# A change to a kernel

A Trainium2 kernel in raw Bass. Each change is traced through the code before it is run; then its result is given, and at the end why.

## The inputs

From the reference program:

~~~python
kernel_name = 'mk_decoder_postln_d1_seqx_r8_1fe567'
~~~

The reference program's inputs, by name, type and shape:

~~~text
x: float32 [32, 128, 128]
ctx_1024: float32 [32, 128, 128]
fside_BxS2_0: float32 [32, 128]
L0_attn_ln0_w: float32 [128]
L0_attn_ln0_b: float32 [128]
L0_attn_ln1_w: float32 [4, 128]
L0_attn_ln1_b: float32 [4, 128]
L0_attn_ln2_w: float32 [4, 128]
L0_attn_ln2_b: float32 [4, 128]
L0_attn_time_decay: float32 [4, 128]
L0_attn_time_first: float32 [4, 128]
L0_attn_tmk: float32 [4, 128]
L0_attn_tmv: float32 [4, 128]
L0_attn_tmr: float32 [4, 128]
L0_attn_Wk: float32 [4, 128, 128]
L0_attn_Wv: float32 [4, 128, 128]
L0_attn_Wr: float32 [4, 128, 128]
L0_attn_Wo: float32 [4, 128, 128]
L0_attn_cmk: float32 [4, 128]
L0_attn_cmr: float32 [4, 128]
L0_attn_Wck: float32 [4, 512, 128]
L0_attn_Wcv: float32 [4, 128, 512]
L0_attn_Wcr: float32 [4, 128, 128]
L0_xattn_Wq: float32 [128, 128]
L0_xattn_Wk: float32 [128, 128]
L0_xattn_Wv: float32 [128, 128]
L0_xattn_Wo: float32 [128, 128]
L0_ffn_router_W: float32 [2, 128, 6]
L0_ffn_router_b: float32 [2, 6]
L0_ffn_gate_bias: float32 [2, 6]
L0_ffn_exp_Wup: float32 [6, 128, 128]
L0_ffn_exp_bup: float32 [6, 128]
L0_ffn_exp_Wg: float32 [6, 128, 128]
L0_ffn_exp_bg: float32 [6, 128]
L0_ffn_exp_Wdown: float32 [6, 128, 128]
L0_ffn_exp_bdown: float32 [6, 128]
L0_ffn_share_Wup: float32 [128, 256]
L0_ffn_share_bup: float32 [256]
L0_ffn_share_Wg: float32 [128, 128]
L0_ffn_share_bg: float32 [128]
L0_ffn_share_Wdown: float32 [128, 128]
L0_ffn_share_bdown: float32 [128]
L0_ffn_norm_w: float32 [2, 128]
~~~

## The kernel

This version passes the check below. Parts that the changes do not touch are left out, as marked.

~~~python
from contextlib import ExitStack
import concourse.bass as bass
from concourse import mybir
P = 128
LAYERS = 4
ROWS = 4
N = ROWS * P
PAD = P + 1
STREAMS = 2
HEADS = 16
HEAD = P // HEADS
GROUPS = HEADS // 4
SPAN = P // 4
WINDOWS = 4 * (SPAN + HEAD)
EXPERTS = 6
SHARED = 2
ROUNDS = 2
FF = 4
EPS = 1e-5
RMS_EPS = 1e-6
FAR = -1e38
TOP = 40.0
F32 = mybir.dt.float32
F32R = mybir.dt.float32r
ALU = mybir.AluOpType
ACT = mybir.ActivationFunctionType
AX = mybir.AxisListType
VEC = {name: 4 * n for n, name in enumerate(
    ["ln1_w", "ln1_b", "ln2_w", "ln2_b", "decay", "first", "tmk", "tmv", "tmr", "cmk", "cmr"])}
VEC_BUP, VEC_SBUP, VEC_BG, VEC_SBG, VEC_N = 44, 50, 52, 58, 59
WR, WK, WV, WO, WCR, WCK, WCV, LAYER_W = 0, 1, 2, 3, 4, 5, 9, 13
UNITS = SHARED + EXPERTS
ROW_LN0W, ROW_LN0B, ROW_NORM, ROW_RB, ROW_GB = 0, P, 2 * P, 4 * P, 4 * P + ROUNDS * EXPERTS
ROW_N = ROW_GB + ROUNDS * EXPERTS
WROWS = 2 * EXPERTS + SHARED
SIGNALS = [
# ... lines 37 to 45 left out
ADDED = dict(
# ... lines 47 to 59 left out
def past(name, p):
    return ADDED[name] * p
def network(nc, xs, ctxT, biasT, bias_rows, wl, wx, we, wrout, vec, rows, bdown, const, dup, out):
    PAIRS = out.shape[0] // (ROWS * STREAMS)
    with ExitStack() as ctx:
        def sb(name, shape, dt=F32):
            return ctx.enter_context(nc.sbuf_tensor(name, shape, dt))
        def per_stream(name, shape, dt=F32):
            return [sb(f"{name}{s}", shape, dt) for s in range(STREAMS)]
        W = sb("W", [P, LAYERS * LAYER_W, P])
        WXO = sb("WXO", [P, P])
        WXH = sb("WXH", [P, 3, P])
        WE = sb("WE", [P, UNITS * 3, P])
        WROUT = sb("WROUT", [P, ROUNDS * EXPERTS])
        VECS = sb("VECS", [P, VEC_N])
        ROWB = sb("ROWB", [P, ROW_N])
        BDOWN = sb("BDOWN", [WROWS, P])
        CONST = sb("CONST", [P, P + 64])
        IDENT = CONST[:, 0:P]
        LOWER = CONST[:, P:P + EXPERTS * EXPERTS]
        PART = CONST[:, P + 36:P + 37]
        NEGEYE = CONST[:, P + 48:P + 48 + GROUPS]
        PLACE = sb("PLACE", [P, 4])
        ONES2 = sb("ONES2", [P, P], F32R)
        WSEL = sb("WSEL", [WROWS, EXPERTS], F32R)
        NEGW = sb("NEGW", [P, LAYERS])
        ZTOP = sb("ZTOP", [P, LAYERS])
        WPAD = sb("WPAD", [P, LAYERS, ROWS * PAD])
        HALF = sb("HALF", [P, ROWS])
        REST = sb("REST", [P, 5 * LAYERS])
        WREST = sb("WREST", [P, LAYERS, 4, P])
# ... lines 91 to 96 left out
        xn = per_stream("xn", [P, ROWS, P])
        hp = per_stream("hp", [P, ROWS, PAD])
        dh = per_stream("dh", [P, ROWS, P])
        mr = per_stream("mr", [P, N])
        mk = per_stream("mk", [P, N])
        mv = per_stream("mv", [P, N])
        sr = per_stream("sr", [P, N])
        kp = per_stream("kp", [P, ROWS, PAD])
        pp = per_stream("pp", [P, ROWS, PAD])
        aa = per_stream("aa", [P, ROWS, PAD])
        cc = per_stream("cc", [P, ROWS, PAD])
        cv = per_stream("cv", [P, ROWS, PAD])
        sa = per_stream("sa", [P, ROWS, PAD])
        sbb = per_stream("sbb", [P, ROWS, PAD])
        num = per_stream("num", [P, ROWS, P])
        kf = per_stream("kf", [P, FF, N])
        WX = kf[0][:, 0, 0:3 * P].rearrange("p (i c) -> p i c", i=3)
        stats = per_stream("stats", [P, ROWS, 6])
        mvar = per_stream("mvar", [P, ROWS, 2])
        veps = per_stream("veps", [P, ROWS])
        rstd = per_stream("rstd", [P, ROWS])
        msq = per_stream("msq", [P, ROWS])
        ctxs = per_stream("ctxs", [P, N])
        hi = per_stream("hi", [P, N], F32R)
        lo = per_stream("lo", [P, N], F32R)
        qn = per_stream("qn", [P, N])
        km = per_stream("km", [P, 4, N])
        vz = per_stream("vz", [P, ROWS * 4, WINDOWS])
        ow = sb("ow", [P, WINDOWS])
        kbias = per_stream("kbias", [P, ROWS])
        bsp = per_stream("bsp", [P, N], F32R)
        smax = per_stream("smax", [P, 4, 32])
        gt = per_stream("gt", [P, ROWS, EXPERTS])
        bi = per_stream("bi", [P, ROWS, EXPERTS])
        cmp1 = per_stream("cmp1", [P, ROWS, EXPERTS * EXPERTS])
        cmp2 = per_stream("cmp2", [P, ROWS, EXPERTS * EXPERTS])
        rank = per_stream("rank", [P, ROWS, EXPERTS])
        gmax = per_stream("gmax", [P, ROWS])
        wts = per_stream("wts", [P, ROWS, WROWS])
        whi = per_stream("whi", [P, ROWS, EXPERTS], F32R)
        ps = [ctx.enter_context(nc.psum_tensor(f"ps{s}", [P, 4, N], F32)) for s in range(STREAMS)]
        def inner(t):
            return t[:, :, 1:PAD]
        def before(t):
            return t[:, :, 0:P]
        def flat(t):
            return t[:, :, :].rearrange("p b t -> p (b t)")
        ee = den = dh
        zz = [inner(t) for t in pp]
        bhi = lo
        wT = [t[0:WROWS, :] for t in hi]
        xa = xn
        first_xn = [inner(t) for t in sa]
        xT = mr
        probs = kf
        x1 = [t[:, 2, :].rearrange("p (b t) -> p b t", b=ROWS) for t in kf]
        brow = [t[:, FF - 1, :] for t in kf]
        mT = [t[:, :].rearrange("p (g t) -> p g t", t=P) for t in hi]
        hT = [t[:, :] for t in mk]
        inv = [t[:, :] for t in mv]
        h_e = [[mk[s][:, :], dh[s][:, :, :].rearrange("p b t -> p (b t)")] for s in range(STREAMS)]
        silu_e = [[mv[s][:, :], num[s][:, :, :].rearrange("p b t -> p (b t)")] for s in range(STREAMS)]
        t_e = [[sr[s][:, :], kf[s][:, 0, :]] for s in range(STREAMS)]
        setup = {n: ctx.enter_context(nc.semaphore("set_" + n)) for n in
                 ("loads", "dup_loads", "pads", "consts", "own", "half", "wx", "we", "ones", "rest")}
        w_loaded = [ctx.enter_context(nc.semaphore(f"w_loaded{l}")) for l in range(LAYERS)]
        sig = {n: [ctx.enter_context(nc.semaphore(f"{n}{s}")) for s in range(STREAMS)] for n in SIGNALS}
        dve_own = [ctx.enter_context(nc.semaphore(f"dve_own{s}")) for s in range(STREAMS)]
        used = [q for pair in sig.values() for q in pair] + dve_own
        def slots(p):
            for k in range(1 if p else 0, 2 * LAYERS + 1):
                time_mix = (k % 2, k // 2) if k < 2 * LAYERS else None
                channel_mix = ((k - 1) % 2, (k - 1) // 2) if k else None
                yield time_mix, channel_mix
        def load_x(sp, s, first):
            sp.dma_start(x0[s][:, :, :], xs[first:first + ROWS, :, :].rearrange("b t c -> t b c")).then_inc(
                sig["x_loaded"][s], 16)
        steps = [0, 0]
        def done(s, ins):
            ins.then_inc(dve_own[s], 1)
            steps[s] += 1
            return steps[s]
        def ahead_stats(dve, s, src):
            for b in range(ROWS):
                n = done(s, nc.vector.bn_stats(next_stats[s][:, b, :], src[s][:, b, :]))
            dve.wait_ge(dve_own[s], n)
            for b in range(ROWS):
                n = done(s, nc.vector.bn_aggr(next_mvar[s][:, b, :], next_stats[s][:, b, :]))
            dve.wait_ge(dve_own[s], n)
            nc.vector.tensor_scalar(next_veps[s][:, :], next_mvar[s][:, :, 1], EPS, None, ALU.add).then_inc(
                sig["next_var"][s], 1)
        def ahead_norm(dve, s, nth=1):
            dve.wait_ge(sig["next_rstd"][s], nth)
            for b in range(ROWS):
                n = done(s, nc.vector.tensor_scalar(x1[s][:, b, :], x0[s][:, b, :], next_mvar[s][:, b, 0:1],
                                                    next_rstd[s][:, b:b + 1], ALU.subtract, ALU.mult))
            dve.wait_ge(dve_own[s], n)
            row = ROWB[:, ROW_LN0W:ROW_LN0W + P].unsqueeze(1).broadcast_to([P, ROWS, P])
            n = done(s, nc.vector.tensor_tensor(x1[s], x1[s], row, ALU.mult))
            dve.wait_ge(dve_own[s], n)
            row = ROWB[:, ROW_LN0B:ROW_LN0B + P].unsqueeze(1).broadcast_to([P, ROWS, P])
            n = done(s, nc.vector.tensor_tensor(x1[s], x1[s], row, ALU.add))
            dve.wait_ge(dve_own[s], n)
        def ahead_root(pool, s, nth):
            pool.wait_ge(sig["next_var"][s], nth)
            nc.gpsimd.tensor_tensor(next_rstd[s][:, :], next_veps[s][:, :], HALF[:, :], ALU.pow).then_inc(
                sig["next_rstd"][s], 1)
        with nc.Block() as block:
            @block.sync
            def _(sp):
                for s in range(STREAMS):
                    load_x(sp, s, s * ROWS)
                sp.dma_start(VECS[:, :], vec).then_inc(setup["loads"], 16)
                sp.dma_start(ROWB[:, :], rows).then_inc(setup["loads"], 16)
                sp.dma_start(CONST[:, :], const).then_inc(setup["loads"], 16)
                sp.dma_start(BDOWN[:, :], bdown).then_inc(setup["dup_loads"], 16)
                sp.dma_start(WROUT[:, :], wrout).then_inc(setup["dup_loads"], 16)
            @block.scalar
            def _(act):
                for l in range(LAYERS):
                    if l == 1:
                        act.wait_ge(setup["loads"], 16 * 3)
                    act.dma_start(W[:, LAYER_W * l:LAYER_W * (l + 1), :], wl[:, LAYER_W * l:LAYER_W * (l + 1), :]
                                  ).then_inc(w_loaded[l], 16)
                act.dma_start(WX, wx[:, 0:3, :]).then_inc(setup["wx"], 16)
                for g in range(4):
                    act.dma_start(WXO[SPAN * g:SPAN * (g + 1), :],
                                  wx[2 * SPAN * (g % 2):2 * SPAN * (g % 2) + SPAN, 3 + g // 2, :]).then_inc(
                        setup["wx"], 16)
                act.dma_start(WE[:, :, :], we).then_inc(setup["we"], 16)
                nc.scalar.activation(NEGW[:, :], VECS[:, VEC["decay"]:VEC["decay"] + LAYERS], ACT.Exp).then_inc(
                    setup["own"], 1)
                act.wait_ge(setup["rest"], 1)
                for l in range(LAYERS):
                    act.wait_ge(w_loaded[l], 16)
                    for i, (which, name) in enumerate(((WK, "tmk"), (WR, "tmr"), (WV, "tmv"), (WCR, "cmr"))):
                        own, at = W[:, LAYER_W * l + which, :], VEC[name] + l
                        rest = REST[:, at - VEC["tmk"]:at - VEC["tmk"] + 1]
                        nc.scalar.activation(WREST[:, l, i, :], own, ACT.Identity, scale=rest)
                        nc.scalar.activation(own, own, ACT.Identity, scale=VECS[:, at:at + 1])
            @block.vector
            def _(dve):
                nc.vector.memset(HALF[:, :], -0.5).then_inc(setup["half"], 1)
                for s in range(STREAMS):
                    dve.wait_ge(sig["x_loaded"][s], 16)
                    ahead_stats(dve, s, x0)
                dve.wait_ge(setup["loads"], 16 * 3)
                nc.vector.tensor_scalar(REST[:, :], VECS[:, VEC["tmk"]:VEC["tmk"] + 5 * LAYERS], -1.0, 1.0, ALU.mult,
                                        ALU.add).then_inc(setup["rest"], 1)
                for s in range(STREAMS):
                    ahead_norm(dve, s)
                    ahead_stats(dve, s, x1)
                nc.vector.tensor_reduce(PLACE[:, :], IDENT.rearrange("p (a t d) -> p t a d", t=4, d=HEAD), AX.XY,
                                        ALU.add)
                nc.vector.tensor_copy(ONES2[:, :], CONST[:, P + 38:P + 39].broadcast_to([P, P]))
                nc.vector.tensor_copy(WSEL[:, :], CONST[0:WROWS, P + 40:P + 40 + EXPERTS])
                nc.vector.tensor_scalar(ZTOP[:, :], VECS[:, VEC["first"]:VEC["first"] + LAYERS], -1.0, TOP,
                                        ALU.mult, ALU.add)
                for s in range(STREAMS):
                    nc.vector.memset(wts[s][:, :, 2 * EXPERTS:WROWS], 1.0)
                dve.wait_ge(setup["own"], 1)
                dve.wait_ge(setup["pads"], 1)
                for l in range(LAYERS):
                    nc.vector.tensor_scalar(WPAD[:, l, :], WPAD[:, l, :], NEGW[:, l:l + 1], None,
                                            ALU.subtract).then_inc(setup["consts"], 1)
                dve.wait_ge(setup["consts"], LAYERS)
                wp = WPAD[:, :, :].rearrange("p l (b t) -> p (l b) t", t=PAD)
                nc.vector.memset(wp[:, :, 0:1], FAR)
            @block.gpsimd
            def _(pool):
                nc.gpsimd.memset(WPAD[:, :, :], 0.0).then_inc(setup["pads"], 1)
                nc.gpsimd.memset(ow[:, :], 0.0).then_inc(setup["ones"], 1)
                pool.wait_ge(setup["ones"], 1)
                nc.gpsimd.memset(ow[:, :].rearrange("p (t r) -> p t r", t=4)[:, :, 0:HEAD], 1.0)
                pool.wait_ge(setup["wx"], 16 * 5)
                for i in range(3):
                    nc.gpsimd.tensor_copy(WXH[:, i, :].rearrange("p (g t d) -> p g t d", g=4, d=HEAD),
                                          WX[:, i, :].rearrange("p (t g d) -> p g t d", g=4, d=HEAD))
                pool.wait_ge(setup["half"], 1)
                for s in range(STREAMS):
                    ahead_root(pool, s, 1)
                for s in range(STREAMS):
                    nc.gpsimd.memset(hp[s][:, :, 0:1], 0.0)
                    nc.gpsimd.memset(kp[s][:, :, 0:1], FAR)
                    nc.gpsimd.memset(smax[s][:, :, :], 0.0)
                    nc.gpsimd.memset(vz[s][:, :, :], 0.0)
                    for t in (aa, cc, cv):
                        nc.gpsimd.memset(t[s][:, :, 0:1], 0.0)
                for s in range(STREAMS):
                    ahead_root(pool, s, 2)
        nc.all_engine_barrier(sems_to_clear=range(used[0].num, used[-1].num + 1))
        with nc.Block() as block:
            both = range(STREAMS)
            @block.sync
            def _(sp):
                for p in range(PAIRS):
                    for s in both:
                        first = ROWS * (STREAMS * p + s)
                        if p:
                            sp.wait_ge(sig["vT"][s], past("vT", p))
                            sp.wait_ge(sig["probs"][s], past("probs", p))
                        sp.dma_start(ctxs[s][:, :], ctxT[:, first * P:first * P + N]).then_inc(
                            sig["ctx_loaded"][s], 16)
                        sp.dma_start(kbias[s][:, :], biasT[:, first:first + ROWS]).then_inc(
                            sig["bias_loaded"][s], 16)
                    for s in both:
                        first = ROWS * (STREAMS * p + s)
                        sp.wait_ge(sig["cv"][s], past("cv", p + 1))
                        sp.dma_start(brow[s][:, :], bias_rows[:, first * P:first * P + N]).then_inc(
                            sig["bias_loaded"][s], 16)
                    if p < PAIRS - 1:
                        for s in both:
                            sp.wait_ge(sig["var"][s], past("var", p) + 2 * LAYERS)
                            load_x(sp, s, ROWS * (STREAMS * (p + 1) + s))
                    for s in both:
                        first = ROWS * (STREAMS * p + s)
                        sp.wait_ge(sig["xn"][s], past("xn", p + 1))
                        sp.dma_start(out[first:first + ROWS, :, :].rearrange("b t c -> t b c"), xn[s][:, :, :]
                                     ).then_inc(sig["stored"][s], 16)
                for s in both:
                    sp.wait_ge(sig["stored"][s], past("stored", PAIRS))
            @block.gpsimd
            def _(pool):
                for p in range(PAIRS):
                    norms = 2 * LAYERS + 1 + ROUNDS + 1
                    order = []
                    for time_mix, channel_mix in slots(0):
                        order += [part[0] for part in (time_mix, channel_mix) if part]
                    seen = [0, 0]
                    def root(s):
                        seen[s] += 1
                        pool.wait_ge(sig["var"][s], past("var", p) + seen[s])
                        nc.gpsimd.tensor_tensor(rstd[s][:, :], veps[s][:, :], HALF[:, :], ALU.pow).then_inc(
                            sig["rstd"][s], 1)
                    for s in order:
                        root(s)
                    for n in range(norms - seen[0]):
                        for s in both:
                            root(s)
                        if n < 2 and p < PAIRS - 1:
                            for s in both:
                                ahead_root(pool, s, past("next_var", p) + n + 1)
            @block.tensor
            def _(pe):
                for p in range(PAIRS):
                    def transposes(s, src, bank):
                        for b in range(ROWS):
                            last = nc.tensor.transpose(ps[s][:, bank, b * P:(b + 1) * P], src[s][:, b, :], IDENT)
                        return last
                    def token_major(s, src, w, bank, first=True, stop=True):
                        for b in range(ROWS):
                            last = nc.tensor.matmul(ps[s][:, bank, b * P:(b + 1) * P], src[:, b * P:(b + 1) * P], w,
                                                    start=first and b == 0, stop=stop, skip_group_check=True)
                        return last
                    def product(s, w, src, bank, start=True, stop=True):
                        return nc.tensor.matmul(ps[s][:, bank, :], w, src, start=start, stop=stop)
                    def shifted_product(s, l, i, which, bank):
                        into = ps[s][:, bank, :].rearrange("p (b t) -> p b t", t=P)
                        nc.tensor.matmul(into, W[:, LAYER_W * l + which, :], inner(hp[s]), start=True, stop=False)
                        return nc.tensor.matmul(into, WREST[:, l, i, :], before(hp[s]), start=False, stop=True)
                    def keep_turning(s, bank, count):
                        for _ in range(count):
                            nc.tensor.matmul(ps[s][:, bank, 0:P], IDENT, IDENT, start=True, stop=True)
                    def turned_rows(p, s, l):
                        if l:
                            pe.wait_ge(sig["xn"][s], past("xn", p) + 2 * l)
                        else:
                            pe.wait_ge(sig["first_xn"][s], past("first_xn", p) + 1)
                            if p:
                                pe.wait_ge(sig["h_out"][s], past("h_out", p))
                        transposes(s, xn if l else first_xn, 0).then_inc(sig["xT"][s], 1)
                    def key(p, s, l):
                        pe.wait_ge(sig["h"][s], past("h", p) + 2 * l + 1)
                        if p and l == 0:
                            pe.wait_ge(sig["silu"][s], past("silu", p))
                        shifted_product(s, l, 0, WK, 1).then_inc(sig["k_ready"][s], 1)
                    def receptance(p, s, l):
                        if p and l == 0:
                            pe.wait_ge(sig["var"][s], past("var", p) - 1)
                        shifted_product(s, l, 1, WR, 3).then_inc(sig["r_ready"][s], 1)
                    def value(p, s, l):
                        if p and l == 0:
                            pe.wait_ge(sig["t_out"][s], past("t_out", p))
                        shifted_product(s, l, 2, WV, 2).then_inc(sig["v_ready"][s], 1)
                    def time_mixed(p, s, l):
                        pe.wait_ge(sig["rwkv"][s], past("rwkv", p) + l + 1)
                        token_major(s, num[s][:, :, :].rearrange("p b t -> p (b t)"), W[:, LAYER_W * l + WO, :],
                                    0).then_inc(sig["wo"][s], 1)
                    def features(c, m, f):
                        product(c, W[:, LAYER_W * m + WCK + f, :], mk[c][:, :], f).then_inc(sig["kf"][c], 1)
                    def features_out(c, m, f):
                        pe.wait_ge(sig["squared"][c], past("squared", p) + FF * m + f + 1)
                        return token_major(c, kf[c][:, f, :], W[:, LAYER_W * m + WCV + f, :], 1, f == 0, f == FF - 1)
                    def keys_and_values(s):
                        pe.wait_ge(sig["relu"][s], past("relu", p) + FF * LAYERS)
                        pe.wait_ge(sig["ctx_loaded"][s], past("ctx_loaded", p) + 16)
                        product(s, WXH[:, 1, :], ctxs[s][:, :], 2).then_inc(sig["kT"][s], 1)
                        token_major(s, ctxs[s], WXH[:, 2, :], 3).then_inc(sig["vT"][s], 1)
                    def turned(s):
                        pe.wait_ge(sig["xn"][s], past("xn", p) + 2 * LAYERS)
                        transposes(s, xn, 0).then_inc(sig["xT"][s], 1)
                    def queries(s):
                        pe.wait_ge(sig["h"][s], past("h", p) + 2 * LAYERS + 1)
                        product(s, WXH[:, 0, :], xT[s][:, :], 1).then_inc(sig["qT"][s], 1)
                    def scores_by_query(s, b):
                        toks = slice(b * P, (b + 1) * P)
                        if b == 0:
                            pe.wait_ge(sig["q_kept"][s], past("q_kept", p) + 1)
                            pe.wait_ge(sig["k_kept"][s], past("k_kept", p) + 1)
                            pe.wait_ge(sig["v_kept"][s], past("v_kept", p) + 1)
                            pe.wait_ge(sig["bias_split"][s], past("bias_split", p) + 1)
                        else:
                            pe.wait_ge(sig["heads_out"][s], past("heads_out", p) + b)
                        for g in range(4):
                            parts = slice(32 * g, 32 * g + 2)
                            bias = bsp[s][parts, toks].unsqueeze(1).broadcast_to([2, 4, P])
                            nc.tensor.matmul(ps[s][:, g, :].rearrange("p (t k) -> p t k", t=4), ONES2[parts, :], bias,
                                             start=True, stop=False, skip_group_check=True)
                        for g in range(4):
                            part = slice(32 * g, 32 * g + 32)
                            last = nc.tensor.matmul(ps[s][:, g, :].rearrange("p (t k) -> p t k", t=4),
                                                    qn[s][part, toks], km[s][part, :, toks], start=False, stop=True,
                                                    skip_group_check=True)
                        last.then_inc(sig["s_ready"][s], 1)
                    def turn_maxima(s, b):
                        pe.wait_ge(sig["s_max"][s], past("s_max", p) + b + 1)
                        nc.tensor.transpose(ps[s][:, 0, 0:P], smax[s][:, :, :].rearrange("p g t -> p (g t)"),
                                            IDENT).then_inc(sig["mT"][s], 1)
                        keep_turning(s, 3, 3)
                    def scores_by_key(s, b):
                        pe.wait_ge(sig["mT_out"][s], past("mT_out", p) + b + 1)
                        for g in range(4):
                            parts = slice(32 * g, 32 * g + GROUPS)
                            nc.tensor.matmul(ps[s][:, g, :], ONES2[parts, :],
                                             mT[s][parts, :, :].rearrange("p t q -> p (t q)"),
                                             start=True, stop=False, skip_group_check=True)
                        toks = slice(b * P, (b + 1) * P)
                        for t in range(4):
                            for g in range(4):
                                part = slice(32 * g, 32 * g + 32)
                                last = nc.tensor.matmul(ps[s][:, g, t * P:(t + 1) * P], km[s][part, t, toks],
                                                        qn[s][part, toks], start=False, stop=t == 3,
                                                        skip_group_check=True)
                        last.then_inc(sig["st_ready"][s], 1)
                    def weighted(s, b):
                        pe.wait_ge(sig["probs"][s], past("probs", p) + b + 1)
                        for t in range(4):
                            at = slice(SPAN * t, SPAN * (t + 1))
                            for g in range(4):
                                nc.tensor.matmul(ps[s][SPAN * g:SPAN * (g + 1), 0, 0:P], vz[s][:, 4 * b + g, at],
                                                 probs[s][:, g, t * P:(t + 1) * P], start=t == 0, stop=t == 3,
                                                 skip_group_check=True)
                            for g in range(4):
                                last = nc.tensor.matmul(ps[s][SPAN * g:SPAN * (g + 1), 0, P:2 * P], ow[:, at],
# ... lines 451 to 502 left out
                    def heads_joined(s):
                        pe.wait_ge(sig["divided"][s], past("divided", p) + 1)
                        token_major(s, hT[s], WXO[:, :], 1).then_inc(sig["attn"][s], 1)
# ... lines 506 to 524 left out
                    if p == 0:
                        pe.wait_ge(setup["we"], 16)
                        pe.wait_ge(setup["dup_loads"], 16 * 2)
                    for j in range(ROUNDS):
                        def turned_tokens(s):
                            if j == 0:
                                pe.wait_ge(sig["xn"][s], past("xn", p) + 2 * LAYERS + 1)
                            else:
                                pe.wait_ge(sig["x_new"][s], past("x_new", p) + j)
                            transposes(s, x if j else xn, 0).then_inc(sig["xT"][s], 1)
                        def up(u, streams=both):
                            for s in streams:
                                if u:
                                    pe.wait_ge(sig["h_out"][s], past("h_out", p) + UNITS * j + u)
                                else:
                                    pe.wait_ge(sig["h"][s], past("h", p) + 2 * LAYERS + 2 + j)
                                product(s, WE[:, u, :], xT[s][:, :], 0).then_inc(sig["up"][s], 1)
                        def gate(u):
                            n = UNITS * j + u
                            for s in both:
                                pe.wait_ge(sig["h_out"][s], past("h_out", p) + n + 1)
                                if n:
                                    pe.wait_ge(sig["silu"][s], past("silu", p) + n)
                                product(s, WE[:, UNITS + u, :], h_e[s][u % 2], 1).then_inc(sig["g_ready"][s], 1)
                        def router(s):
                            for b in range(ROWS):
                                last = nc.tensor.matmul(ps[s][:, 2, b * EXPERTS:(b + 1) * EXPERTS],
                                                        xT[s][:, b * P:(b + 1) * P],
                                                        WROUT[:, j * EXPERTS:(j + 1) * EXPERTS],
                                                        start=b == 0, stop=True, skip_group_check=True)
                            last.then_inc(sig["gate"][s], 1)
# ... lines 556 to 614 left out
            def _(act):
                for p in range(PAIRS):
                    def vecs(name, l):
                        return VECS[:, VEC[name] + l:VEC[name] + l + 1]
                    def normed_h(p, s, l, half):
                        act.wait_ge(sig["xT"][s], past("xT", p) + 2 * l + half)
                        nc.scalar.activation(inner(hp[s]), ps[s][:, 0, :].rearrange("p (b t) -> p b t", t=P),
                                             ACT.Identity, scale=vecs(f"ln{half}_w", l),
                                             bias=vecs(f"ln{half}_b", l)).then_inc(sig["h"][s], 1)
                    def keys_kept(s):
                        act.wait_ge(sig["kT"][s], past("kT", p) + 1)
                        for t in range(4):
                            last = nc.scalar.activation(km[s][:, t, :], ps[s][:, 2, :], ACT.Identity,
                                                        scale=PLACE[:, t:t + 1])
                        last.then_inc(sig["k_kept"][s], 1)
                    def values_kept(s):
                        act.wait_ge(sig["vT"][s], past("vT", p) + 1)
                        nc.scalar.activation(vz[s][:, :, :].rearrange("p n (t r) -> p n t r", t=4)[:, :, :, 0:HEAD],
                                             ps[s][:, 3, :].rearrange("p (n t d) -> p n t d", t=4, d=HEAD),
                                             ACT.Identity).then_inc(sig["v_kept"][s], 1)
                    def tokens_kept(s):
                        act.wait_ge(sig["xT"][s], past("xT", p) + 2 * LAYERS + 1)
                        nc.scalar.activation(xT[s][:, :], ps[s][:, 0, :], ACT.Identity).then_inc(sig["h"][s], 1)
                    def queries_kept(s):
                        act.wait_ge(sig["qT"][s], past("qT", p) + 1)
                        nc.scalar.activation(qn[s][:, :], ps[s][:, 1, :], ACT.Identity).then_inc(sig["q_kept"][s], 1)
                    def key_and_receptance(p, s, l):
                        act.wait_ge(sig["k_ready"][s], past("k_ready", p) + l + 1)
                        nc.scalar.activation(inner(kp[s]), ps[s][:, 1, :].rearrange("p (b t) -> p b t", t=P),
                                             ACT.Identity).then_inc(sig["kp"][s], 1)
                        act.wait_ge(sig["r_ready"][s], past("r_ready", p) + l + 1)
                        nc.scalar.activation(sr[s][:, :], ps[s][:, 3, :], ACT.Sigmoid).then_inc(sig["sr"][s], 1)
                    def decays(p, s, l):
                        nc.scalar.preload_act_table_set("natural_log_exp_and_others")
                        act.wait_ge(sig["args"][s], past("args", p) + 3 * l + 1)
                        nc.scalar.activation(inner(cc[s]), inner(cc[s]), ACT.Exp).then_inc(sig["decays"][s], 1)
                        act.wait_ge(sig["args"][s], past("args", p) + 3 * l + 2)
                        nc.scalar.activation(inner(aa[s]), inner(aa[s]), ACT.Exp, scale=-1.0).then_inc(
                            sig["decays"][s], 1)
                        act.wait_ge(sig["args"][s], past("args", p) + 3 * l + 3)
                        nc.scalar.activation(zz[s], zz[s], ACT.Exp, bias=vecs("first", l)).then_inc(
                            sig["decays"][s], 1)
                    def inverse_of(p, s, l):
                        act.wait_ge(sig["den"][s], past("den", p) + l + 1)
                        nc.scalar.activation(den[s][:, :, :], den[s][:, :, :], ACT.Ln).then_inc(
                            sig["act_own"][s], 1)
                        act.wait_ge(sig["act_own"][s], past("act_own", p) + l + 1)
                        nc.scalar.activation(den[s][:, :, :], den[s][:, :, :], ACT.Exp, scale=-1.0).then_inc(
                            sig["inv"][s], 1)
                    def relu(c, m, f):
                        act.wait_ge(sig["kf"][c], past("kf", p) + FF * m + f + 1)
                        nc.scalar.activation(kf[c][:, f, :], ps[c][:, f, :], ACT.Relu).then_inc(sig["relu"][c], 1)
                    def square(c, m, f):
                        act.wait_ge(sig["relu"][c], past("relu", p) + FF * m + f + 1)
                        nc.scalar.activation(kf[c][:, f, :], kf[c][:, f, :], ACT.Square).then_inc(
                            sig["squared"][c], 1)
# ... lines 671 to 711 left out
                    def exponentials(s, b):
                        act.wait_ge(sig["st_ready"][s], past("st_ready", p) + b + 1)
                        act.wait_ge(sig["bias_loaded"][s], past("bias_loaded", p) + 32)
                        if b:
                            act.wait_ge(sig["pv"][s], past("pv", p) + b)
                        nc.scalar.activation(probs[s][:, :, :].rearrange("p a b -> p (a b)"),
                                             ps[s][:, :, :].rearrange("p a b -> p (a b)"), ACT.Exp,
                                             bias=kbias[s][:, b:b + 1], scale=HEAD ** -0.5).then_inc(
                            sig["probs"][s], 1)
                    def heads_to_sbuf(s, b):
                        act.wait_ge(sig["pv"][s], past("pv", p) + b + 1)
                        toks = slice(b * P, (b + 1) * P)
                        nc.scalar.activation(inv[s][:, toks], ps[s][:, 0, P:2 * P], ACT.Ln)
                        nc.scalar.activation(hT[s][:, toks], ps[s][:, 0, 0:P], ACT.Identity).then_inc(
                            sig["heads_out"][s], 1)
# ... lines 727 to 738 left out
                        def up_out(u):
                            n = UNITS * j + u
                            at = VEC_SBUP + u if u < SHARED else VEC_BUP + u - SHARED
                            for s in both:
                                act.wait_ge(sig["up"][s], past("up", p) + n + 1)
                                if n > 1:
                                    act.wait_ge(sig["t_out"][s], past("t_out", p) + n - 1)
                                nc.scalar.activation(h_e[s][u % 2], ps[s][:, 0, :], ACT.Identity,
                                                     bias=VECS[:, at:at + 1]).then_inc(sig["h_out"][s], 1)
# ... lines 748 to 773 left out
            def _(dve):
                steps[:] = [0, 0]
                for p in range(PAIRS):
                    norms = [0, 0]
                    halves = [0, 0]
                    def need(s, n):
                        dve.wait_ge(dve_own[s], n)
                    def variances(s, src, eps, rms=False):
# ... lines 782 to 787 left out
                        if rms:
                            n = done(s, nc.vector.tensor_tensor(msq[s][:, :], mvar[s][:, :, 0], mvar[s][:, :, 0],
                                                                ALU.mult))
                            need(s, n)
                            nc.vector.scalar_tensor_tensor(veps[s][:, :], msq[s][:, :], eps, mvar[s][:, :, 1],
                                                           ALU.add, ALU.add).then_inc(sig["var"][s], 1)
                        else:
                            nc.vector.tensor_scalar(veps[s][:, :], mvar[s][:, :, 1], eps, None, ALU.add).then_inc(
                                sig["var"][s], 1)
                    def normed(s, dst, src):
                        norms[s] += 1
                        dve.wait_ge(sig["rstd"][s], past("rstd", p) + norms[s])
                        for b in range(ROWS):
                            last = nc.vector.tensor_scalar(dst[s][:, b, :], src[s][:, b, :], mvar[s][:, b, 0:1],
                                                           rstd[s][:, b:b + 1], ALU.subtract, ALU.mult)
                        return last
                    def vecs(name, l):
                        return VECS[:, VEC[name] + l:VEC[name] + l + 1]
                    def back(s, l, n):
                        dve.wait_ge(sig["h"][s], past("h", p) + 2 * l + n)
                        need(s, done(s, nc.vector.tensor_tensor(dh[s][:, :, :], inner(hp[s]), before(hp[s]),
                                                                ALU.subtract)))
                    def mix(s, l, dst, name):
                        return nc.vector.scalar_tensor_tensor(
                            dst[s][:, :].rearrange("p (b t) -> p b t", t=P), dh[s][:, :, :], vecs(name, l),
                            before(hp[s]), ALU.mult, ALU.add)
                    def bias_parts(s):
                        dve.wait_ge(sig["bias_loaded"][s], past("bias_loaded", p) + 32)
                        need(s, done(s, nc.vector.tensor_scalar(brow[s][:, :], brow[s][:, :], HEAD ** 0.5, None,
                                                                ALU.mult)))
                        need(s, done(s, nc.vector.tensor_copy(bhi[s][:, :], brow[s][:, :])))
                        need(s, done(s, nc.vector.tensor_scalar(bhi[s][:, :], bhi[s][:, :].bitcast(F32), PART, None,
                                                                ALU.mult)))
                        nc.vector.tensor_tensor(bsp[s][:, :], brow[s][:, :], bhi[s][:, :].bitcast(F32),
                                                ALU.subtract).then_inc(sig["bias_split"][s], 1)
                    def maxima(s, b):
                        dve.wait_ge(sig["s_ready"][s], past("s_ready", p) + b + 1)
                        nc.vector.tensor_reduce(smax[s][:, :, 0:GROUPS],
                                                ps[s][:, :, :].rearrange("p g (t k) -> p g t k", k=P),
                                                AX.X, ALU.max).then_inc(sig["s_max"][s], 1)
                    def maxima_to_blocks(s, b):
                        dve.wait_ge(sig["mT"][s], past("mT", p) + b + 1)
                        nc.vector.tensor_tensor(mT[s][:, :, :],
                                                ps[s][:, 0, 0:P].unsqueeze(1).broadcast_to([P, GROUPS, P]),
                                                NEGEYE.unsqueeze(2).broadcast_to([P, GROUPS, P]),
                                                ALU.mult).then_inc(sig["mT_out"][s], 1)
                    def first_normed(s):
                        for b in range(ROWS):
                            last = nc.vector.tensor_scalar(
                                first_xn[s][:, b, :], x1[s][:, b, :], next_mvar[s][:, b, 0:1],
                                next_rstd[s][:, b:b + 1], ALU.subtract, ALU.mult)
                        last.then_inc(sig["first_xn"][s], 1)
                    def arguments(p, s, l):
                        dve.wait_ge(sig["kp"][s], past("kp", p) + l + 1)
                        need(s, done(s, nc.vector.tensor_tensor_scan(flat(pp[s]), WPAD[:, l, :], flat(kp[s]), FAR,
                                                                     ALU.add, ALU.max)))
                        need(s, done(s, nc.vector.tensor_tensor(ee[s][:, :, :], inner(kp[s]), before(pp[s]),
                                                                ALU.subtract)))
                        nc.vector.tensor_scalar(inner(cc[s]), ee[s][:, :, :], NEGW[:, l:l + 1], 0.0, ALU.add,
                                                ALU.min).then_inc(sig["args"][s], 1)
                        nc.vector.tensor_scalar(inner(aa[s]), ee[s][:, :, :], NEGW[:, l:l + 1], 0.0, ALU.add,
                                                ALU.max).then_inc(sig["args"][s], 1)
                        nc.vector.tensor_scalar(zz[s], ee[s][:, :, :], ZTOP[:, l:l + 1], None,
                                                ALU.min).then_inc(sig["args"][s], 1)
                    def numerators(p, s, l):
                        v = ps[s][:, 2, :].rearrange("p (b t) -> p b t", t=P)
                        dve.wait_ge(sig["v_ready"][s], past("v_ready", p) + l + 1)
                        dve.wait_ge(sig["decays"][s], past("decays", p) + 3 * l + 1)
                        n_cv = done(s, nc.vector.tensor_tensor(inner(cv[s]), inner(cc[s]), v, ALU.mult))
                        dve.wait_ge(sig["decays"][s], past("decays", p) + 3 * l + 2)
                        n_b = done(s, nc.vector.tensor_tensor_scan(flat(sbb[s]), flat(aa[s]), flat(cc[s]), 0.0,
                                                                   ALU.mult, ALU.add))
                        dve.wait_ge(sig["decays"][s], past("decays", p) + 3 * l + 3)
                        done(s, nc.vector.tensor_tensor(num[s][:, :, :], zz[s], v, ALU.mult))
                        need(s, n_b)
                        nc.vector.tensor_tensor(den[s][:, :, :], zz[s], before(sbb[s]), ALU.add).then_inc(
                            sig["den"][s], 1)
                        return n_cv
                    def gated(p, s, l, n_cv):
                        need(s, n_cv)
                        n_a = done(s, nc.vector.tensor_tensor_scan(flat(sa[s]), flat(aa[s]), flat(cv[s]), 0.0,
                                                                   ALU.mult, ALU.add))
                        need(s, n_a)
                        need(s, done(s, nc.vector.tensor_tensor(num[s][:, :, :], num[s][:, :, :], before(sa[s]),
                                                                ALU.add)))
                        dve.wait_ge(sig["sr"][s], past("sr", p) + l + 1)
                        n_sr = done(s, nc.vector.tensor_tensor(
                            num[s][:, :, :], num[s][:, :, :], sr[s][:, :].rearrange("p (b t) -> p b t", t=P),
                            ALU.mult))
                        dve.wait_ge(sig["inv"][s], past("inv", p) + l + 1)
                        need(s, n_sr)
                        nc.vector.tensor_tensor(num[s][:, :, :], num[s][:, :, :], den[s][:, :, :],
                                                ALU.mult).then_inc(sig["rwkv"][s], 1)
                    def rows_added(p, s, l):
                        dve.wait_ge(sig["wo"][s], past("wo", p) + l + 1)
                        need(s, done(s, nc.vector.tensor_tensor(
                            x[s][:, :, :], x[s][:, :, :] if l else x1[s], ps[s][:, 0, :].rearrange("p (b t) -> p b t", t=P),
                            ALU.add)))
                        variances(s, x, EPS)
                    for time_mix, channel_mix in slots(p):
# ... lines 888 to 910 left out
                        if channel_mix:
                            dve.wait_ge(sig["sig"][c], past("sig", p) + m + 1)
                            dve.wait_ge(sig["cv"][c], past("cv", p) + m + 1)
                            need(c, done(c, nc.vector.tensor_tensor(sr[c][:, :], sr[c][:, :], ps[c][:, 1, :],
                                                                    ALU.mult)))
                            need(c, done(c, nc.vector.tensor_tensor(
                                x[c][:, :, :], x[c][:, :, :], sr[c][:, :].rearrange("p (b t) -> p b t", t=P), ALU.add)))
                            if m == LAYERS - 1:
                                need(c, done(c, nc.vector.tensor_tensor(x[c][:, :, :], x[c][:, :, :], x0[c][:, :, :],
                                                                        ALU.add)))
                            variances(c, x, EPS)
                    maxima(0, 0)
# ... lines 923 to 931 left out
                    for s in both:
                        dve.wait_ge(sig["inverse"][s], past("inverse", p) + 1)
                        nc.vector.tensor_tensor(hT[s], hT[s], inv[s], ALU.mult).then_inc(sig["divided"][s], 1)
                        dve.wait_ge(sig["attn"][s], past("attn", p) + 1)
                        need(s, done(s, nc.vector.tensor_tensor(
                            x[s][:, :, :], xa[s][:, :, :], ps[s][:, 1, :].rearrange("p (b t) -> p b t", t=P), ALU.add)))
                        variances(s, x, EPS)
                        normed(s, xa, x).then_inc(sig["xn"][s], 1)
                    for j in range(ROUNDS):
# ... lines 941 to 944 left out
                        for s in both:
                            dve.wait_ge(sig["gate"][s], past("gate", p) + j + 1)
                            need(s, done(s, nc.vector.tensor_tensor(
                                gt[s][:, :, :], ps[s][:, 2, 0:ROWS * EXPERTS].rearrange("p (b e) -> p b e", e=EXPERTS),
                                rb, ALU.add)))
                            need(s, done(s, nc.vector.tensor_tensor(bi[s][:, :, :], gt[s][:, :, :], gb, ALU.add)))
                            for b in range(ROWS):
                                shape = [P, EXPERTS, EXPERTS]
# ... lines 953 to 960 left out
                            need(s, done(s, nc.vector.tensor_tensor(cmp2[s][:, :, :], cmp2[s][:, :, :], lower,
                                                                    ALU.mult)))
                            need(s, done(s, nc.vector.tensor_tensor(cmp1[s][:, :, :], cmp1[s][:, :, :],
                                                                    cmp2[s][:, :, :], ALU.add)))
                            need(s, done(s, nc.vector.tensor_reduce(
                                rank[s][:, :, :].rearrange("p b e -> p (b e)"),
                                cmp1[s][:, :, :].rearrange("p b (e f) -> p (b e) f", f=EXPERTS), AX.X, ALU.add)))
                            need(s, done(s, nc.vector.tensor_scalar(rank[s][:, :, :], rank[s][:, :, :], 1.5, -1e30,
                                                                    ALU.is_gt, ALU.mult)))
                            need(s, done(s, nc.vector.tensor_tensor(gt[s][:, :, :], gt[s][:, :, :], rank[s][:, :, :],
                                                                    ALU.add)))
                            need(s, done(s, nc.vector.tensor_reduce(gmax[s][:, :], gt[s][:, :, :], AX.X, ALU.max)))
                            nc.vector.tensor_tensor(gt[s][:, :, :], gt[s][:, :, :],
                                                    gmax[s][:, :].unsqueeze(2).broadcast_to([P, ROWS, EXPERTS]),
                                                    ALU.subtract).then_inc(sig["gate_max"][s], 1)
                        for u in range(UNITS):
                            n = UNITS * j + u
                            for s in both:
                                dve.wait_ge(sig["silu"][s], past("silu", p) + n + 1)
                                if n > 1:
                                    dve.wait_ge(sig["z_part"][s], past("z_part", p) + n - 1)
                                mul = nc.vector.tensor_tensor(t_e[s][u % 2], silu_e[s][u % 2], h_e[s][u % 2], ALU.mult)
                                if u < SHARED:
                                    mul.then_inc(sig["t_out"][s], 1)
                                else:
                                    halves[s] = done(s, mul)
                            if u == 0:
                                for s in both:
                                    dve.wait_ge(sig["gate_exp"][s], past("gate_exp", p) + j + 1)
                                    need(s, done(s, nc.vector.tensor_reduce(gmax[s][:, :], gt[s][:, :, :], AX.X, ALU.add)))
                                    need(s, done(s, nc.vector.reciprocal(gmax[s][:, :], gmax[s][:, :])))
                                    need(s, done(s, nc.vector.tensor_tensor(
                                        gt[s][:, :, :], gt[s][:, :, :],
                                        gmax[s][:, :].unsqueeze(2).broadcast_to([P, ROWS, EXPERTS]), ALU.mult)))
                                    need(s, done(s, nc.vector.tensor_copy(whi[s][:, :, :], gt[s][:, :, :])))
                                    n1 = done(s, nc.vector.tensor_copy(wts[s][:, :, 0:EXPERTS], whi[s][:, :, :].bitcast(F32)))
# ... lines 997 to 1000 left out
                            if u >= SHARED:
                                for s in both:
                                    need(s, halves[s])
                                    dve.wait_ge(sig["wb"][s], past("wb", p) + EXPERTS * j + u - SHARED + 1)
                                    nc.vector.tensor_tensor(t_e[s][u % 2], t_e[s][u % 2], ps[s][:, 2, :],
                                                            ALU.mult).then_inc(sig["t_out"][s], 1)
                            if u > SHARED and p < PAIRS - 1:
                                step, s = divmod(u - SHARED - 1, STREAMS)
# ... lines 1009 to 1018 left out
                        for s in both:
                            src = x if j else xa
                            dve.wait_ge(sig["z_done"][s], past("z_done", p) + j + 1)
                            need(s, done(s, nc.vector.tensor_tensor(
                                x[s][:, :, :], src[s][:, :, :], ps[s][:, 3, :].rearrange("p (b t) -> p b t", t=P),
                                ALU.add)))
                            variances(s, x, RMS_EPS, rms=True)
                        if j == ROUNDS - 1 and p < PAIRS - 1:
                            arguments(p + 1, 0, 0)
                        for s in both:
                            norms[s] += 1
                            dve.wait_ge(sig["rstd"][s], past("rstd", p) + norms[s])
                            for b in range(ROWS):
                                last = nc.vector.scalar_tensor_tensor(
                                    x[s][:, b, :], x[s][:, b, :], rstd[s][:, b:b + 1],
                                    ROWB[:, ROW_NORM + j * P:ROW_NORM + (j + 1) * P], ALU.mult, ALU.mult)
                            last.then_inc(sig["x_new"][s], 1)
                    for s in both:
                        dve.wait_ge(sig["x_new"][s], past("x_new", p) + ROUNDS)
                        need(s, done(s, nc.vector.tensor_tensor(x[s][:, :, :], x[s][:, :, :], xa[s][:, :, :],
                                                                ALU.add)))
                        variances(s, x, EPS)
                    if p < PAIRS - 1:
# ... lines 1042 to 1044 left out
                    if p < PAIRS - 1:
                        gated(p + 1, 0, 0, n_cv)
                        dve.wait_ge(sig["xn"][0], past("xn", p + 1))
                        rows_added(p + 1, 0, 0)
        nc.all_engine_barrier(sems_to_clear=range(used[0].num, used[-1].num + 1))
def kernel(**inputs):
    import numpy as np
# ... lines 1052 to 1058 left out
    def chunks(w):
        return [w[:, i:i + P] for i in range(0, w.shape[1], P)]
# ... lines 1061 to 1105 left out
    args = [nc.dram_tensor(n, v.shape, mb.dt.from_np(v.dtype), kind="ExternalInput").ap() for n, v in arrays.items()]
    out = nc.dram_tensor("out", a["x"].shape, F32, kind="ExternalOutput").ap()
# ... lines 1108 to 1111 left out
~~~

## The check

Each version is built for the chip and then run in the instruction-level simulator with its race detector on. The run must end, and the outputs must be finite and agree with the reference within bounds. A version can fail by a data race, a semaphore race, a deadlock, NaN or inf, wrong values, a read of memory that it has not written, or a refusal by the build. The simulator fills memory that was never written with NaN and refuses most reads of bytes that still belong to an earlier tile.

## Change 1, to the kernel above

~~~diff
--- before.py
+++ after.py
@@ -269,6 +269,7 @@
                 pool.wait_ge(setup["ones"], 1)
                 nc.gpsimd.memset(ow[:, :].rearrange("p (t r) -> p t r", t=4)[:, :, 0:HEAD], 1.0)
                 pool.wait_ge(setup["wx"], 16 * 5)
+                nc.gpsimd.scalar_tensor_tensor(num[0][:, :, :], num[0][:, :, :], 1.0, zz[0], ALU.add, ALU.mult)
                 for i in range(3):
                     nc.gpsimd.tensor_copy(WXH[:, i, :].rearrange("p (g t d) -> p g t d", g=4, d=HEAD),
                                           WX[:, i, :].rearrange("p (t g d) -> p g t d", g=4, d=HEAD))
~~~

### Trace

1. The diff has one hunk, in the setup block's `pool` function. After `pool.wait_ge(setup["wx"], 16 * 5)` and before the three `WXH` copies it adds `nc.gpsimd.scalar_tensor_tensor(num[0][:, :, :], num[0][:, :, :], 1.0, zz[0], ALU.add, ALU.mult)`. It reads `num[0]` and `zz[0]`, writes `num[0]` in place, and has no semaphore increment.

2. Shapes. `num` is `per_stream("num", [P, ROWS, P])`, so `num[0]` is [128, 4, 128]. `zz = [inner(t) for t in pp]`, and `inner` takes `t[:, :, 1:PAD]` of a [128, 4, 129] buffer, so `zz[0]` is [128, 4, 128]. The three operands agree, and all are SBUF fp32, so the rule that GpSimd has no PSUM access is not touched. No space is added.

3. Is the instruction legal on GpSimd? The printed code calls `scalar_tensor_tensor` only on `nc.vector`; on `nc.gpsimd` it prints `tensor_tensor`, `tensor_copy` and `memset`. The Trainium skill describes GpSimd as running software kernels and lists common operations, but does not say that this form is refused there. A refusal by the builder is possible but no printed line establishes one.

4. Who writes `num[0]` before this point? In the setup block, the sync queue loads `x0`, `VECS`, `ROWB`, `CONST`, `BDOWN`, `WROUT`. The scalar queue loads `W`, `WX`, `WXO`, `WE` and writes `NEGW`, `WREST`. The vector queue writes `HALF`, the `next_*` statistics, `REST`, `x1` (a view of `kf[s][:, 2, :]`), `PLACE`, `ONES2`, `WSEL`, `ZTOP`, `wts`, `WPAD`. The pool queue writes `WPAD`, `ow`, `WXH`, `next_rstd`, and column 0 of `hp`, `kp`, `aa`, `cc`, `cv`, with `smax` and `vz` whole. None of these is `num[0]`.

5. Are there aliases that fill it? `silu_e[0][1]` is a view of `num[0]`, written by the activation queue in the expert rounds of the second block, after the barrier. The first printed write of `num[0]` is in `numerators`: `nc.vector.tensor_tensor(num[s][:, :, :], zz[s], v, ALU.mult)`, again in the second block. The setup block runs once, before `nc.all_engine_barrier`, so the new read has no earlier pair to draw on.

6. Who writes `zz[0]`, that is `pp[0][:, :, 1:129]`? The first writer is `tensor_tensor_scan(flat(pp[s]), ...)` in `arguments`, in the second block. The setup pool memsets cover `hp`, `kp` and `(aa, cc, cv)`, not `pp`. So the second input is also unwritten. Lines 91 to 96 are left out, and they sit among the `sb` declarations, where `x`, `x0`, `next_*` must be named; they precede any block and no engine instruction is due there.

7. Does the simulator stop at the read? The check lists "a read of memory that it has not written" and fills such memory with NaN. Both inputs are NaN-filled: (NaN + 1.0) * NaN = NaN, for all 512 elements of each partition. Either the read is refused as uninitialised, or NaN is produced on the way. The read is the earlier event, since the result exists only after it.

8. Would the NaN reach an output if the read were allowed? `numerators` overwrites all of `num[0]` in trip l = 0 before `gated` reads it, so the garbage is dead. That makes the fault one of reading, not of values: the outputs would match.

9. Is a race added? In the setup block no other engine touches `num[0]` or `pp[0]`. The second block's first write comes after the all-engine barrier that follows the block. The next pool instruction writes `WXH` and reads `WX`, a view of `kf[0][:, 0, ...]`, disjoint from `num[0]`; the preceding one writes `ow`. The Trainium skill warns that consecutive Pool instructions do not order the eight cores, but each core reads and writes only its own 16 partitions here. No race arises.

10. Semaphores and progress. No increment or wait is added; `setup["wx"]` still reaches 80 from one `WX` load and four `WXO` loads. The pool stream is lengthened by one instruction, which no one waits on. No deadlock follows.

11. Ranking. The read of `num[0]` and `pp[0]` before any write is certain on every schedule, as it depends on program position alone. NaN made by the same instruction comes second, and a build refusal of the opcode on GpSimd is the remaining possibility. The forecast is a failure on a read of memory never written.

Verdict before the run: it reads memory that it has not written, or goes out of bounds (chance of passing: 4 in 100).

### Result

The version was refused by the build.

~~~text
ValueError: I-202: Engine Pool is invalid for TensorScalarPtr instruction. Must be DVE. A scalar_tensor_tensor runs only on the Vector engine (DVE), and the compiler refuses the program. Use nc.vector.scalar_tensor_tensor
  line 1109, in kernel: network(nc, *args, out)
  line 265, in network: @block.gpsimd
  line 272, in _: nc.gpsimd.scalar_tensor_tensor(num[0][:, :, :], num[0][:, :, :], 1.0, zz[0], ALU.add, ALU.mult)
~~~

## Trying a fix

The message refuses the line that change 1 adds: the builder lowers `scalar_tensor_tensor` to TensorScalarPtr and allows a `scalar_tensor_tensor` only on DVE, while the line issues it from `@block.gpsimd` on Pool. Step 3 left this possibility open. No other printed Pool line uses the form. A repair has to issue the instruction from the vector queue, in the setup block. That alone would expose the fault of steps 4 to 6: `num[0]` and `zz[0]` are first written after the barrier, by `numerators` and `arguments`, so the setup read would meet unwritten memory. Both operands therefore need a memset first, and a wait between write and read. The vector function suits both, since `done` and `dve_own[0]` already order its own steps.

~~~diff
--- before.py
+++ after.py
@@ -255,4 +255,8 @@
                 for s in range(STREAMS):
                     nc.vector.memset(wts[s][:, :, 2 * EXPERTS:WROWS], 1.0)
+                done(0, nc.vector.memset(num[0][:, :, :], 0.0))
+                n = done(0, nc.vector.memset(zz[0], 0.0))
+                dve.wait_ge(dve_own[0], n)
+                nc.vector.scalar_tensor_tensor(num[0][:, :, :], num[0][:, :, :], 1.0, zz[0], ALU.add, ALU.mult)
                 dve.wait_ge(setup["own"], 1)
                 dve.wait_ge(setup["pads"], 1)
@@ -270,5 +274,4 @@
                 nc.gpsimd.memset(ow[:, :].rearrange("p (t r) -> p t r", t=4)[:, :, 0:HEAD], 1.0)
                 pool.wait_ge(setup["wx"], 16 * 5)
-                nc.gpsimd.scalar_tensor_tensor(num[0][:, :, :], num[0][:, :, :], 1.0, zz[0], ALU.add, ALU.mult)
                 for i in range(3):
                     nc.gpsimd.tensor_copy(WXH[:, i, :].rearrange("p (g t d) -> p g t d", g=4, d=HEAD),
~~~

The instruction now runs on the engine that accepts it, and both operands are written before it reads them. `done` keeps `steps[0]` equal to the count in `dve_own[0]`; the barrier clears the semaphore and the second vector function resets `steps`. The result is zero and is overwritten before use. The remaining risk is an alias of `num[0]` or `pp[0]` in the left-out lines 91 to 96, which likely hold separate declarations, so a pass is expected. Chance of passing: 93 in 100.

The patched version passed the check.

The run confirms that the operation builds on the Vector engine and that the whole patch passes the check; the patched version was not run on a chip. It cures the refusal. The memsets and the wait were not tested alone, so the unwritten read is not proven by a run. The patch gives up Pool and the place after the `WX` wait. "A repair has to issue the instruction from the vector queue" holds for this instruction only: an add and a multiply, issued separately, would be another route on Pool, not tried here. The alias named as the remaining risk cannot lie in lines 91 to 96: `num` and `pp` are allocated below them, so those lines cannot hold a view of either. That the zeros are overwritten before use rests in part on left-out lines 888 to 910, where the calls of `numerators` and `arguments` for the first layers must stand.

## Why change 1 failed

The build ties this instruction to one engine, and it refuses the call while `network` is tracing the Pool body, before anything can run. The operands play no part in that refusal: shapes, dtype and memory agree. Before the change the kernel was protected by issuing the form only through `nc.vector`, as in `mix`, and by giving Pool plain two-tensor operations, as in `ahead_root`.

On a chip. The build refuses this version, so no program exists and nothing reaches a chip.

The trace in hindsight. Step 3 went wrong. It noted that the printed code "calls `scalar_tensor_tensor` only on `nc.vector`" and still left a refusal as "possible but no printed line establishes one". Step 11 then ranked it last, behind a read that needs a built program to happen. A build refusal comes before any read, so the legality of the engine should have been weighed first. The Trainium skill's GPSIMD Engine Reference names `tensor_tensor`, `tensor_copy`, `memset` and `iota` for that engine, and its VectorE page names `scalar_tensor_tensor` among the instructions it discusses; with the kernel's own usage, these were hints of the refusal, and the message settles it.

Steps 4 to 6 hold on the printed lines: the operands were unwritten there. The patched version writes both before it reads them, so no run showed that fault. Step 7's claim about the simulator was never reached. Steps 9 and 10 hold.

To carry over. When a change puts an instruction on an engine where the kernel uses it nowhere else, settle whether that engine accepts the instruction before tracing its data: `scalar_tensor_tensor` is refused on `nc.gpsimd` by the build, ahead of any fault in what it reads.
